# A change to a kernel

A Trainium2 kernel in raw Bass. Each change is traced through the code before it is run; then its result is given, and at the end why.

## The inputs

From the reference program:

~~~python
kernel_name = 'mk_flamingo_gated_d2_seqx_r4_ec4d10'
~~~

The reference program's inputs, by name, type and shape:

~~~text
x: float32 [4, 1024, 256]
ctx_1024: float32 [4, 77, 256]
mask_BxSxS2_bk0: bool [4, 1024, 77]
mask_1x1xSxS2_bk0: bool [1, 1, 1024, 77]
g_xattn: float32 [2]
g_ffn: float32 [2]
L0_xattn_Wq: float32 [256, 256]
L0_xattn_Wk: float32 [256, 256]
L0_xattn_Wv: float32 [256, 256]
L0_ffn_A: float32 [6, 100, 16]
L0_ffn_B: float32 [6, 16, 256]
L0_ffn_w_gate: float32 [256, 6]
L0_ffn_wt_w: float32 [256, 256]
L0_ffn_wt_b: float32 [256]
L0_ffn_wd_w: float32 [256, 256]
L0_ffn_wd_b: float32 [256]
L0_ffn_scale: float32 [1]
L1_xattn_Wv: float32 [16, 16]
L1_xattn_Wk: float32 [16, 16]
L1_xattn_Wq: float32 [16, 16]
L1_xattn_Wo: float32 [256, 256]
L1_xattn_bo: float32 [256]
L1_ffn_g_info: float32 [12, 2, 256]
L1_ffn_W_qkv: float32 [256, 768]
L1_ffn_W_proj: float32 [256, 256]
L1_ffn_b_proj: float32 [256]
~~~

## The kernel

This version passes the check below. Parts that the changes do not touch are left out, as marked.

~~~python
from contextlib import ExitStack
import numpy as np
import concourse.bass as bass
from concourse import mybir
F32 = mybir.dt.float32
BF16 = mybir.dt.bfloat16
U8 = mybir.dt.uint8
ALU = mybir.AluOpType
ACT = mybir.ActivationFunctionType
AX = mybir.AxisListType.X
B, S, C = 4, 1024, 256
KX = 77
# ... lines 13 to 15 left out
P = 128
# ... lines 17 to 20 left out
UNITS = B * 4
# ... lines 22 to 26 left out
NEG_ROW, POS_ROW, MAX_ROW = 96, 97, 98
def build_program(nc, ins, out):
    ctx = ExitStack()
    with ctx:
# ... lines 31 to 34 left out
        X = sb("X", [P, NT, C])
# ... lines 36 to 230 left out
        for m in range(2 * UNITS):
            if half_in(m) is not None:
                TURNS1.append(("half", half_in(m)))
# ... lines 234 to 241 left out
        V2 = R3[:, :].rearrange("p (u k n) -> p u k n", u=UNITS, k=TB)
        On2 = R1[:, :].rearrange("p (k u n) -> p k (u n)", u=UNITS, k=TB)
# ... lines 244 to 247 left out
        QST = [v.bitcast(BF16).rearrange("p (j n) -> p j n", j=4) for v in (R2[:, 0:2048], R2[:, 4096:6144])]
        KST = [v.bitcast(BF16).rearrange("p (j n) -> p j n", j=4) for v in (R2[:, 2048:4096], R2[:, 6144:8192])]
# ... lines 250 to 269 left out
        sm2 = sb("sm2", [P, 936])
# ... lines 271 to 346 left out
        s_mst = [sem(f"max_stacks_loaded{n}") for n in range(2)]
        s_one = sem("max_row_factor_set")
        s_mrw = [sem(f"max_rows_in_dram{n}") for n in range(2)]
        s_row = [sem(f"max_rows_loaded{n}") for n in range(2)]
        s_turn = sem("turn_filled")
        s_tfree = sem("turn_free")
        s_sco = sem("scores2")
        s_sfree = sem("score_bank_free")
        s_pv2 = sem("values2_product")
        s_oe2 = sem("out2_copied")
        s_vst = sem("values_staged")
        s_vpre = sem("value_stage_preset")
        s_rc2 = sem("out2_recip")
        s_avg = sem("registers_averaged")
        s_out = sem("output_written")
        OnT2 = W[:, 0:2048].rearrange("p (u j n) -> p u j n", u=2, j=2)
        SIM_READ, CLS_DONE = 2, 23
        STACK2_DMAS = 14
        QM_ORDER, KM_ORDER, CLS_ROW, MROWS = (0, 0, 1), (0, 1, 0), 48, 50
        MSTACK_DMAS = (12 + 3 * 2 + 4 + 2)
        SCORE_BANKS = [n % 3 for n in range(63)] + [1]
        def score_bank(n):
            return bank(4 + SCORE_BANKS[n])
        def bank_turn(n):
            return next(d for d in range(1, 8) if SCORE_BANKS[n - d] == SCORE_BANKS[n])
        LEAD = 6
        PROLOGUE, left = [("register scores", 0)], list(range(32 - LEAD))
        def add_tiles(n):
            for a in left[:n]:
                PROLOGUE.append(("tile", a))
                if a == 15:
                    PROLOGUE.append(("rows", 0))
            del left[:n]
        add_tiles(2)
        for b in range(B):
            if b + 1 < B:
                PROLOGUE.append(("register scores", b + 1))
            add_tiles(2)
            PROLOGUE.append(("register transposes", b))
            add_tiles(2)
            PROLOGUE.append(("register values", b))
            add_tiles(1)
            PROLOGUE.append(("register sum", b))
# ... lines 390 to 404 stand in the diff
        ROWS1, ROWS0, ROWS1_LAST = flat.index(("rows", 1)), flat.index(("rows", 0)), flat_last.index(("rows", 1))
        def ln_chunk_buf(c):
            return XN[:, c % 2]
        @block.sync
        def _(sp):
            def load_x(b):
                sp.dma_start(X[:, TB * b:TB * b + TB, :],
                             ins["x"][b].rearrange("(i p) c -> p i c", p=P)).then_inc(s_x[b], 16)
            load_x(0)
            for dst, src in ((ctxT, ins["ctxT"]), (wk0, ins["wk0T"]), (wq0, ins["wq0"]), (wv0, ins["wv0T"])):
                sp.dma_start(dst, src.rearrange("(j p) n -> p j n", p=P)).then_inc(s_w0, 16)
            for b in range(1, B):
                load_x(b)
            for b in range(B):
                sp.dma_start(M0[:, b, :], ins["mask0T"][b]).then_inc(s_m0, 16)
            for i, n in enumerate(("g_xattn", "g_ffn")):
                sp.dma_start(graw[:, 2 * i:2 * i + 2],
                             ins[n].rearrange("(a n) -> a n", a=1).to_broadcast([P, 2])).then_inc(s_g, 16)
            sp.dma_start(wg, ins["w_gate"].rearrange("(j p) n -> p j n", p=P)).then_inc(s_wf, 16)
            sp.dma_start(ballT, ins["ballT"].rearrange("(j p) n -> p j n", p=P)).then_inc(s_wf, 16)
            sp.dma_start(wtT, ins["wtT"].rearrange("(j p) n -> p j n", p=P)).then_inc(s_wf, 16)
            sp.dma_start(wdT, ins["wdT"].rearrange("(j p) n -> p j n", p=P)).then_inc(s_wf, 16)
            sp.dma_start(AT[0:NB16, :], ins["AT"]).then_inc(s_wf, 16)
            sp.wait_ge(s_fc, 2)
            sp.dma_start(A1x[1:L, 0:NB16], ins["A1"][1:L, :]).then_inc(s_wf, 16)
            sp.dma_start(BWt[:, :, 96], ins["wt_b"].rearrange("(j p) -> p j", p=P),
                         allow_slow_non_contiguous=True).then_inc(s_wf, 16)
            sp.dma_start(BW[97:98, :], ins["wd_b"].rearrange("(a n) -> a n", a=1)).then_inc(s_wf, 16)
            sp.dma_start(fscale, ins["scale"].rearrange("(a n) -> a n", a=1).to_broadcast([P, 1])).then_inc(s_wf, 16)
            sp.dma_start(wo1[:, :, :], ins["wo1T"].rearrange("(j p) n -> p j n", p=P)).then_inc(s_w1, 16)
            sp.dma_start(wproj[:, :, :], ins["wproj"].rearrange("(j p) n -> p j n", p=P)).then_inc(s_w1, 16)
            sp.dma_start(bo1[:, :], ins["bo1"].rearrange("(a n) -> a n", a=1).to_broadcast([P, C])).then_inc(s_w1, 16)
            sp.dma_start(bp2[:, :], ins["bproj"].rearrange("(a n) -> a n", a=1).to_broadcast([P, C])).then_inc(s_w1, 16)
            for i, n in enumerate(("wv1T", "wk1T", "wq1")):
                for g in range(8):
                    sp.dma_start(w16[16 * g:16 * g + 16, i, :], ins[n]).then_inc(s_w1, 16)
            sp.wait_ge(s_kr, 5)
            sp.dma_start(KXP.rearrange("a (j p) n -> p a j n", p=P), kpart).then_inc(s_kw, 16)
            sp.wait_ge(s_kw, 16)
            sp.wait_ge(s_u, NC)
            sp.wait_ge(s_dl, NC)
            sp.dma_start(M1u, ins["mask1T"]).then_inc(s_m1, 16)
            for n, p in enumerate(K_ORDER):
# ... lines 448 to 463 left out
            for u in range(UNITS):
# ... lines 465 to 477 left out
            for c in range(NC):
                rows = slice(C * (c // 2), C * (c // 2) + C)
                t = slice(512 * (c % 2), 512 * (c % 2) + 512)
                sp.wait_ge(s_ql, c + 1)
                for a in range(3):
                    sp.dma_start(QP[a, rows, t].rearrange("(j p) n -> p j n", p=P), PB2[:, 0, a]).then_inc(s_qw, 16)
                sp.wait_ge(s_kl, c + 1)
                for a in range(3):
                    sp.dma_start(KP[a, rows, t].rearrange("(j p) n -> p j n", p=P), PB2[:, 1, a]).then_inc(s_kw2, 16)
            CRu = CR.rearrange("k b g t -> k (b g) t")
            def load_parts(u, j):
                for dst, parts, order in ((QST[j], QP, Q_ORDER), (KST[j], KP, K_ORDER)):
                    for n, a in enumerate(order):
                        src = parts[a].rearrange("(u j d) t -> u d j t", u=UNITS, d=D)
                        sp.dma_start(dst[16 * n:16 * n + 16], src[u]).then_inc(s_stk[j], 16)
            def load_class_rows(u, j):
                for dst, k in ((QST[j], 0), (KST[j], 2)):
# ... lines 495 to 500 left out
            def load_max_parts(u, j):
                for n, a in enumerate(QM_ORDER):
                    src = QP[a].rearrange("(u g j d) t -> u g d j t", u=UNITS, g=2, d=D)
# ... lines 504 to 507 left out
                for n, a in enumerate(KM_ORDER):
                    src = KP[a].rearrange("(u j d) (h t) -> u h d j t", u=UNITS, d=D, h=2)
# ... lines 510 to 518 left out
                    sp.dma_start(KM[j][v], src[2:4, 512 * t:512 * t + 512].unsqueeze(1)
                                 .to_broadcast([2, 4, 512])).then_inc(s_mst[j], 16)
            def load_max_stacks(u, j):
                load_max_parts(u, j)
                load_max_class_rows(u, j)
            sp.wait_ge(s_qw, 48 * NC)
            sp.wait_ge(s_kw2, 48 * NC)
            sp.wait_ge(s_sim, NC)
            load_max_parts(0, 0)
            sp.wait_ge(s_sc2, CLS_DONE)
            for k in (2, 0, 1, 3):
                for b in range(B):
                    row = TB * (B * k + b)
                    sp.dma_start(CR[k, b].rearrange("g (i n) -> i g n", n=P),
                                 clsT[row:row + TB].unsqueeze(1).to_broadcast([TB, 4, P])
                                 ).then_inc(s_clw if k != 2 else s_clw2, 16)
                if k == 2:
                    sp.wait_ge(s_clw2, 16 * B)
                    sp.dma_start(crow.rearrange("p (b t) -> p b t", b=B),
                                 CR[2, :, 0, :].unsqueeze(0)).then_inc(s_crl, 16)
            sp.wait_ge(s_clw, 16 * 3 * B)
            load_max_class_rows(0, 0)
            load_max_stacks(1, 1)
            def store_row(j, half, filled, stored):
                sp.wait_ge(s_tfree, filled)
                sp.dma_start(MR[half], mro[:, half, :]).then_inc(s_mrw[half], 16)
                sp.wait_ge(s_mrw[half], 16 * stored + 16)
                sp.dma_start(QST[j][MAX_ROW:MAX_ROW + 1, :, 512 * half:512 * half + 512],
                             MR[half].rearrange("(h q) n -> h (q n)", h=4).unsqueeze(0)).then_inc(s_row[half], 16)
            sp.wait_ge(s_rq, B)
            load_parts(0, 0)
            store_row(0, 0, 2 + 17, 0)
            sp.wait_ge(s_one, 1)
            load_class_rows(0, 0)
            load_parts(1, 1)
            sp.wait_ge(s_one, 2)
            load_class_rows(1, 1)
            def body_sp(u, j, last=False, load=True):
                base = 2 + TURNS0 + TURNS * u + 1
                store_row(j, 1, base + (ROWS1_LAST if last else ROWS1), u)
                if load:
                    load_max_stacks(u + 2, j)
                if not last:
                    store_row(1 - j, 0, base + ROWS0, u + 1)
# ... lines 563 to 573 stand in the diff
                             X[:, 4 * c:4 * c + 4, :]).then_inc(s_out, 16)
            sp.wait_ge(s_out, 16 * NC)
        @block.gpsimd
        def _(pool):
            pool.memset(identF[:, :], 0.0).then_inc(s_const, 1)
            pool.memset(blk[:, :], 1.0).then_inc(s_const, 1)
            pool.memset(mhalf[:, :], -0.5).then_inc(s_const, 1)
            pool.memset(masked, 1e-9 * 16.0).then_inc(s_const, 1)
            pool.wait_ge(s_const, 4)
            pool.affine_select(out=identF[:, :], in_=identF[:, :], compare_op=ALU.not_equal, fill=1.0,
                               base=0, pattern=[[-1, P]], channel_multiplier=1).then_inc(s_const, 1)
            pool.wait_ge(s_const, 5)
            pool.tensor_copy(identB[:, :], identF[:, :]).then_inc(s_const, 1)
            pool.affine_select(out=blk[:, :], in_=blk[:, :], compare_op=ALU.is_ge, fill=0.0,
                               base=0, pattern=[[-16, 8]], channel_multiplier=1).then_inc(s_const, 1)
            pool.wait_ge(s_const, 7)
            pool.affine_select(out=blk[:, :], in_=blk[:, :], compare_op=ALU.is_ge, fill=0.0,
                               base=15, pattern=[[16, 8]], channel_multiplier=-1).then_inc(s_const, 1)
            def ln_rstd(k):
                for b in range(B):
                    v = slice(TB * b, TB * b + TB)
                    pool.wait_ge(s_ag, B * k + b + 1)
                    pool.tensor_scalar(rstd[:, v], mv[:, v, 1], LN_EPS, None, ALU.add).then_inc(s_rs, 1)
                    pool.wait_ge(s_rs, 2 * (B * k + b) + 1)
                    pool.tensor_tensor(rstd[:, v], rstd[:, v], mhalf[:, v], ALU.pow).then_inc(s_rs, 1)
            ln_rstd(0)
            pool.memset(A1x[0:L, :], 1.0).then_inc(s_fc, 1)
            pool.wait_ge(s_fc, 1)
            pool.memset(A1x[0:1, 0:97], 0.0).then_inc(s_fc, 1)
            for e in range(E):
                pool.memset(wtie[:, e:e + 1], float(E - e)).then_inc(s_fc, 1)
            ln_rstd(1)
            ln_rstd(2)
            pool.wait_ge(s_w1, 16 * 28)
            pool.wait_ge(s_gt, 1)
            pool.tensor_scalar(bo1[:, :], bo1[:, :], gates[:, 1:2], None, ALU.mult).then_inc(s_gb, 1)
            pool.wait_ge(s_gb, 1)
            for n in range(2 * NC):
                if n >= FIRST:
                    pool.wait_ge(s_pr, n + 1)
                    if n // 2 >= 2:
                        pool.wait_ge(s_pw[n // 2 % 2], 16 * (n // 4))
                    pool.wait_ge(s_pl, n)
                    pool.tensor_copy(PB[:, n // 2 % 2, 1, n % 2], xres[:, n // 2 % 2, n % 2]).then_inc(s_pm, 1)
# ... lines 618 to 625 left out
            pool.memset(regm, 0.0).then_inc(s_c2, 1)
            pool.memset(ones2, 1.0).then_inc(s_c2, 1)
            pool.memset(onesb, 1.0).then_inc(s_c2, 1)
            pool.wait_ge(s_c2, 4)
            for q in range(2):
                v = Rfull[64 * q:64 * q + 64]
                pool.affine_select(out=v, in_=v, compare_op=ALU.not_equal, fill=1.0, base=0,
                                   pattern=[[-REG, 8], [-1, REG]], channel_multiplier=1).then_inc(s_c2, 1)
                pool.wait_ge(s_c2, 5 + q)
            for b in range(B):
                pool.memset(regm[0:REG, TB * b:TB * b + 1], 1.0).then_inc(s_c2, 1)
            ln_rstd(3)
            pool.wait_ge(s_qk, 1)
            pool.wait_ge(s_qc, 3)
            pool.tensor_tensor(qgn, qgn, mhalf[:, 0:2], ALU.pow).then_inc(s_qc, 1)
            pool.tensor_scalar(bp2[:, :], bp2[:, :], gates[:, 3:4], None, ALU.mult).then_inc(s_gb2, 1)
            for c in range(NC):
                pool.wait_ge(s_qm, c + 1)
                pool.tensor_tensor(PB2[:, 0, 2], res2[:, 0], PB2[:, 0, 1], ALU.subtract).then_inc(s_ql, 1)
                pool.wait_ge(s_km, c + 1)
                pool.tensor_tensor(PB2[:, 1, 2], res2[:, 1], PB2[:, 1, 1], ALU.subtract).then_inc(s_kl, 1)
            pool.wait_ge(s_kl, NC)
            pool.wait_ge(s_sim, NC)
            pool.wait_ge(s_kw2, 48 * NC)
            pool.wait_ge(s_qw, 48 * NC)
            for j in range(2):
                pool.memset(VST[j], 0.0).then_inc(s_vpre, 1)
            pool.wait_ge(s_vpre, 2)
            for j in range(2):
                pool.memset(VST[j][:, :, :, D:D + 1], 1.0).then_inc(s_vpre, 1)
            pool.wait_ge(s_vf, NC)
            def stage_values(u, j):
                pool.tensor_copy(VST[j][:, :, :, 0:D].unsqueeze(1),
                                 V2[:, bass.ds(u, 1)].rearrange("p u k (j d) -> p u k j d", j=4)).then_inc(s_vst, 1)
            for j in range(2):
                stage_values(j, j)
            pool.wait_ge(s_vst, 2)
            pool.wait_ge(s_rq, B)
            for j in range(2):
                pool.memset(KST[j][NEG_ROW:MAX_ROW + 1], 1.0).then_inc(s_one, 1)
                pool.wait_ge(s_one, j + 1)
            pool.wait_ge(s_gb2, 1)
            pool.wait_ge(s_xn, 4 * NC)
# ... lines 669 to 678 stand in the diff
            act.activation(gates[:, :], graw, ACT.Tanh).then_inc(s_gt, 1)
            for n, (dst, i, rows, cols) in enumerate(
                    [(kT0[:, j, :], 4 + j, P, 308) for j in range(2)]
                    + [(KW0[:, j, :], 6 + j, P, 308) for j in range(2)]):
                act.wait_ge(s_ks, n + 1)
                act.copy(dst, bank(i)[0:rows, 0:cols]).then_inc(s_ksc, 1)
            for n in range(2):
                act.wait_ge(s_ks, 5 + n)
                act.copy(V0[:, 2 * n:2 * n + 2, :], bank(4 + n)[0:KX, :].rearrange("p (b n) -> p b n", b=2)).then_inc(s_ksc, 1)
            def ln_copy(k, then=lambda c: None):
                for c in range(NC):
                    act.wait_ge(s_tr, NC * k + c + 1)
                    act.copy(XNT[:, :, 512 * c:512 * c + 512],
                             bank(2 * (c % 2), 2).rearrange("p (j t) -> p j t", j=2)).then_inc(s_xt, 1)
                    then(c)
            ln_copy(0)
            for b in range(B):
                act.wait_ge(s_nb0, 3 * b + 3)
                act.activation(P0[:, b, :], bank(4 + 2 * (b % 2), 2)[0:KX, :], ACT.Exp, bias=nb0[:, b:b + 1],
                               scale=1.0 / 16, accum_out=den0[:, b:b + 1]).then_inc(s_e0, 1)
            for j in range(2):
                act.wait_ge(s_fs, j + 1)
                act.copy(BWt[:, j, 0:NB16], bank(4 + j)[:, 0:NB16]).then_inc(s_fsc, 1)
            act.wait_ge(s_fs, 3)
            act.copy(BW[0:97, :], bank(6)[0:97, 0:C]).then_inc(s_fsc, 1)
            def y_copy(c):
                act.wait_ge(s_y, c + 1)
                act.copy(yg[:, 512 * c:512 * c + 512], bank(5 + c % 2)[0:NB16 + E, :]).then_inc(s_yc, 1)
            ln_copy(1, lambda c: y_copy(c - 1) if c >= 1 else None)
            y_copy(NC - 1)
            act.wait_ge(s_k1, 1)
            act.copy(k1T, bank(0, 2).rearrange("p (j n) -> p j n", j=2)[:, :, 0:308]).then_inc(s_k1c, 1)
            act.wait_ge(s_k1, 2)
            act.copy(kpart[:, 0], bank(2, 2).rearrange("p (j n) -> p j n", j=2)[:, :, 0:308]).then_inc(s_k1c, 1)
            for c in range(NC):
                act.wait_ge(s_ot, c + 1)
                act.copy(OHT[:, 512 * c:512 * c + 512], bank(4 + c % 2)[0:98, :]).then_inc(s_otc, 1)
            for c in range(NC):
                v = attn[:, 4 * c:4 * c + 4, :]
                act.wait_ge(s_ad, c + 1)
                act.activation(v, v, ACT.Exp, scale=C ** -0.5).then_inc(s_ae, 1)
            for c in range(NC):
                act.wait_ge(s_at, c + 1)
# ... lines 722 to 762 left out
            for m in range(2 * UNITS):
# ... lines 764 to 772 left out
                if m + 2 < 2 * UNITS:
# ... lines 774 to 779 left out
            act.wait_ge(s_onT, NC)
            for c in range(NC):
                act.wait_ge(s_tr, NC * 4 + c + 1)
                act.copy(XNT[:, :, 512 * c:512 * c + 512],
                         bank(2 * (c % 2), 2).rearrange("p (j t) -> p j t", j=2)).then_inc(s_xt, 1)
            def copy_sums(c):
                act.wait_ge(s_sim, c + 1)
                if c >= 1:
                    act.wait_ge(s_smt, c)
                act.copy(sums, bank(0)).then_inc(s_smc, 1)
            for c in range(NC):
                q = bank(2, 2).rearrange("p (j t) -> p j t", j=2)
                act.wait_ge(s_qp, 3 * c + 1)
                if c >= 2:
                    act.wait_ge(s_sim, c - 1)
                    act.wait_ge(s_qrr, c // 2)
                act.copy(Qf[:, c % 2], q).then_inc(s_qf, 1)
                act.wait_ge(s_qf, c + 1)
                if c >= 1:
                    act.wait_ge(s_qw, 48 * c)
                act.copy(PB2[:, 0, 0], Qf[:, c % 2]).then_inc(s_qh, 1)
                act.activation(Qsq[:, c % 2], Qf[:, c % 2], ACT.Square).then_inc(s_qs, 1)
                act.wait_ge(s_qr, c + 1)
                act.copy(PB2[:, 0, 1], res2[:, 0]).then_inc(s_qm, 1)
                act.wait_ge(s_kf, c + 1)
                if c >= 1:
                    act.wait_ge(s_kw2, 48 * c)
                act.copy(PB2[:, 1, 0], KT[:, :, 512 * c:512 * c + 512]).then_inc(s_kh, 1)
                act.wait_ge(s_krs, c + 1)
                act.copy(PB2[:, 1, 1], res2[:, 1]).then_inc(s_km, 1)
                if c >= 1:
                    copy_sums(c - 1)
            copy_sums(NC - 1)
            act.wait_ge(s_smk, 2 * NC)
            act.activation(rn2, rn2, ACT.Sqrt).then_inc(s_rp, 1)
            for b in range(B):
                act.wait_ge(s_rm, 2 * b + 2)
                if b >= 1:
                    act.wait_ge(s_rpt, b)
                act.activation(Pn, bank(4, 2), ACT.Exp, bias=rnm[:, b:b + 1], scale=0.25,
                               accum_out=rden[:, b:b + 1]).then_inc(s_rex, 1)
                act.wait_ge(s_rpt, b + 1)
                if b >= 1:
# ... lines 823 to 832 stand in the diff
            def copy_out2(u, half):
                act.wait_ge(s_pv2, 16 * u + 8 * half + 10)
# ... lines 835 to 857 stand in the diff
                if c >= 2:
                    act.wait_ge(s_wo, n - 1)
                act.copy(OnT2[:, c % 2], bank(2 * (c % 2), 2).rearrange("p (j t) -> p j t", j=2)).then_inc(s_onc, 1)
        @block.tensor
        def _(pe):
            def keep_warm(i, n):
                for _ in range(n):
                    pe.matmul(bank(i), identB[:, :], identB[:, :].unsqueeze(1).to_broadcast([P, 4, P]),
                              start=True, stop=True)
            pe.wait_ge(s_w0, 64)
            for j in range(2):
                for i in range(2):
                    mm = pe.matmul(bank(4 + j)[:, 0:308], wk0[:, i, P * j:P * j + P], ctxT[:, i, :],
                                   start=(i == 0), stop=(i == 1))
                mm.then_inc(s_ks, 1)
            pe.wait_ge(s_ksc, 2)
            for j in range(2):
                for i in range(2):
                    mm = pe.matmul(bank(6 + j)[:, 0:308], wq0[:, i, P * j:P * j + P], kT0[:, i, :],
                                   start=(i == 0), stop=(i == 1))
                mm.then_inc(s_ks, 1)
            for n in range(2):
                for b in (2 * n, 2 * n + 1):
                    for i in range(2):
                        mm = pe.matmul(bank(4 + n)[0:KX, C * (b % 2):C * (b % 2) + C],
                                       ctxT[:, i, KX * b:KX * b + KX], wv0[:, i, :],
                                       start=(i == 0 and b % 2 == 0), stop=(i == 1), skip_group_check=True)
                mm.then_inc(s_ks, 1)
            def ln_transposes(k, then=lambda c: None):
                pe.wait_ge(s_const, 8)
                for c in range(NC):
                    pe.wait_ge(s_xn, NC * k + c + 1)
                    if NC * k + c >= 2:
                        pe.wait_ge(s_xt, NC * k + c - 1)
                    for j in range(2):
                        for i in range(4):
                            mm = pe.transpose(bank(2 * (c % 2) + j)[:, P * i:P * i + P],
                                              ln_chunk_buf(c)[:, i, P * j:P * j + P], identF[:, :])
                    mm.then_inc(s_tr, 1)
                    then(c)
            def scores0(b):
                pe.wait_ge(s_xt, 2 * b + 2)
                if b < 2:
# ... lines 901 to 1065 left out
            def scores1(m):
# ... lines 1067 to 1071 left out
                for j in range(4):
                    n = 4 * m + j
                    if u + 1 < UNITS:
# ... lines 1075 to 1099 left out
            for m in range(2 * UNITS):
# ... lines 1101 to 1105 left out
                if m + 2 < 2 * UNITS:
                    max_transposes1(m + 2)
            values1(2 * UNITS - 1)
            out_transposes1(2 * UNITS - 2)
            out_transposes1(2 * UNITS - 1)
# ... lines 1111 to 1118 left out
            pe.wait_ge(s_on, 2 * UNITS)
# ... lines 1120 to 1217 left out
                                      identF[:, :])
                mm.then_inc(s_rpt, 1)
            def register_values(b):
                pe.wait_ge(s_rpc, b + 1)
                for j in range(2):
                    for k in range(TB):
                        mm = pe.matmul(bank(6)[64 * j:64 * j + 64, 0:P], PnT[:, k, 64 * j:64 * j + 64],
                                       V2[:, 4 * b + 2 * j:4 * b + 2 * j + 2, k, :],
                                       start=(k == 0), stop=(k == TB - 1))
                mm.then_inc(s_rv, 1)
            def register_sum(b):
                pe.wait_ge(s_rk, 2 * b + 2)
                pe.matmul(bank(7)[0:REG, 0:C], Rsel, omk.rearrange("p j n -> p (j n)"),
                          start=True, stop=True).then_inc(s_rsm, 1)
            def take_turn(n, k):
                pe.wait_ge(s_tfree, n + 1)
                return bank(2 * (k % 2), 2)
            def max_tile(n, k, a, j):
                pl = take_turn(n, k)
                q, h = a // 4, a % 4
                for i in range(2):
                    v = slice(64 * i, 64 * i + MROWS)
                    mm = pe.matmul(pl[:, 512 * i:512 * i + 512], QMH[j][h][v, P * q:P * q + P], KM[j][v, h, :],
                                   start=True, stop=True)
                mm.then_inc(s_turn, 1)
            def max_rows(n, k, half):
                pl = take_turn(n, k)
                pe.transpose(pl[0:16, 0:P], MX[:, half].rearrange("p j q -> p (j q)"), identF[:, :]).then_inc(s_turn, 1)
            def out_turn(n, k, half, seen):
                pl = take_turn(n, k)
                pe.wait_ge(s_oe2, seen)
                for i in range(4):
                    mm = pe.transpose(pl[:, P * i:P * i + P], Oe2[:, half, P * i:P * i + P], identF[:, :])
                mm.then_inc(s_turn, 1)
            def values2(u, s, j):
                half, k = s // 8, s % 8
                pe.wait_ge(s_sfree, 4 + 64 * u + 4 * s + 4)
                if k == 0:
                    pe.wait_ge(s_oe2, 2 * u + half + 1)
                for h in range(4):
                    mm = pe.matmul(bank(7)[32 * h:32 * h + 32, :], VST[j][:, k, h, :], PR[:, s % 2, h, :],
                                   start=(k == 0), stop=(k == TB - 1))
                mm.then_inc(s_pv2, 1)
# ... lines 1261 to 1269 stand in the diff
                k = 0
                def turns(entries, k):
                    for what, arg in entries:
# ... lines 1273 to 1278 stand in the diff
                        k += 1
                    return k
                if not last:
                    pe.wait_ge(s_mst[jn], 16 * MSTACK_DMAS * loads)
                plan = PLAN_LAST if last else PLAN
                for n, s in enumerate(ORDER):
                    us, js = (u, j) if s >= SHIFT else (u + 1, jn)
                    if s < SHIFT and last:
                        break
                    if s == 8:
                        pe.wait_ge(s_row[1], 16 * (u + 1))
# ... lines 1290 to 1311 stand in the diff
            for what, arg in PROLOGUE:
                if what == "register scores":
                    register_scores(arg)
                elif what == "register transposes":
                    register_transposes(arg)
                elif what == "register values":
                    register_values(arg)
                elif what == "register sum":
                    register_sum(arg)
                else:
                    if n == 0:
                        pe.wait_ge(s_mst[0], 16 * MSTACK_DMAS)
                    if what == "tile":
                        max_tile(n, n + 1, arg, 0)
                    else:
                        pe.wait_ge(s_tfree, n + 2)
                        max_rows(n, n + 1, arg)
                    n += 1
            pe.wait_ge(s_one, 2)
            pe.wait_ge(s_stk[0], 16 * STACK2_DMAS)
            pe.wait_ge(s_row[0], 16)
            pe.wait_ge(s_rgn, B)
            for i in range(4 * SHIFT):
                scores2(0, i // 4, i % 4, 0)
                if i < LEAD:
                    max_tile(n + i, n + i + 1, 32 - LEAD + i, 0)
# ... lines 1338 to 1348 stand in the diff
                if c >= 2:
                    pe.wait_ge(s_onc, n - 1)
                for j in range(2):
                    for i in range(4):
                        b, t = c // 2, 4 * (c % 2) + i
                        mm = pe.transpose(bank(2 * (c % 2) + j)[:, P * i:P * i + P],
                                          On2[:, t, C * b + P * j:C * b + P * j + P], identF[:, :])
                mm.then_inc(s_onT, 1)
            transposes2(0)
            for c in range(NC):
                n = NC + c
                if c + 1 < NC:
                    transposes2(c + 1)
                pe.wait_ge(s_onc, n + 1)
                if c >= 2:
                    pe.wait_ge(s_x3, n - 1)
                for i in range(4):
                    o = bank(4 + 2 * (c % 2) + i // 2)[:, C * (i % 2):C * (i % 2) + C]
                    for j in range(2):
                        mm = pe.matmul(o, OnT2[:, c % 2, j, P * i:P * i + P], wproj[:, j, :],
                                       start=(i % 2 == 0 and j == 0), stop=(j == 1), skip_group_check=True)
                mm.then_inc(s_wo, 1)
        @block.vector
        def _(dve):
            def ln_stats(k, before):
                for b in range(B):
                    before(b)
                    for i in range(TB * b, TB * b + TB):
                        dve.bn_stats(stats[:, i, :], X[:, i, :]).then_inc(s_st, 1)
                    for i in range(TB * b, TB * b + TB):
                        dve.wait_ge(s_st, NT * k + i + 1)
                        ins_ = dve.bn_aggr(mv[:, i, :], stats[:, i, :])
                    ins_.then_inc(s_ag, 1)
                    if k == 0 and b >= 1:
                        ln_chunks(k, range(2 * b - 2, 2 * b), lambda c: None)
                    if k >= 1 and b == 2:
                        ln_chunks(k, range(2), lambda c: None)
            def ln_chunks(k, chunks, then):
                for c in chunks:
                    dve.wait_ge(s_rs, 2 * (B * k + c // 2) + 2)
                    if NC * k + c >= 2:
                        before = (0, NC, 2 * NC, 4 * NC)[k]
                        dve.wait_ge(s_tr, before + (2 * (c - 1) if k == 2 and c >= 2 else c - 1))
# ... lines 1392 to 1549 left out
            def maxima1(m, between=lambda: None):
                u, v = m // 2, slice(4 * (m % 2), 4 * (m % 2) + 4)
                reduce1(u, range(v.start, v.start + 2))
                between()
# ... lines 1554 to 1577 left out
            for m in range(2 * UNITS):
                n = half_in(m)
                if m + 2 < 2 * UNITS:
# ... lines 1581 to 1588 left out
            copy_out1(2 * UNITS - 1)
            normalise1(2 * UNITS - 2)
            normalise1(2 * UNITS - 1)
# ... lines 1592 to 1719 left out
            def reduce_tile(n, k, a):
                half, q, h = a // 16, a // 4 % 4, a % 4
                turn_wait(n)
                dve.tensor_reduce(MX[:, half, h, q:q + 1], bank(2 * (k % 2), 2), AX, ALU.max).then_inc(s_tfree, 1)
            def rows_turn(n, k, half):
                turn_wait(n)
                dve.tensor_scalar(mro[:, half, :], bank(2 * (k % 2))[0:16, 0:P], -1.0, None,
                                  ALU.mult).then_inc(s_tfree, 1)
            def normalise2(n, k, u, half):
                O = bank(2 * (k % 2)).rearrange("p (q j d) -> p q j d", q=4, j=4)
                dve.wait_ge(s_tfree, 2 + n)
                turn_wait(n)
                dve.reciprocal(rc2, O[:, :, :, D]).then_inc(s_rc2, 1)
                dve.wait_ge(s_rc2, 2 * u + half + 1 + B)
                dst = On2[:, 4 * half:4 * half + 4, bass.ds(64 * u, 64)].rearrange("p q (j d) -> p q j d", j=4)
                dve.tensor_tensor(dst, O[:, :, :, 0:D], rc2.unsqueeze(3).to_broadcast([P, 4, 4, D]),
                                  ALU.mult).then_inc(s_tfree, 1)
            dve.sem_inc(s_tfree, 2)
            n = 0
            for what, arg in PROLOGUE:
                if what == "register scores":
                    register_maximum(arg)
                elif what == "register values":
                    register_masked(arg)
                elif what == "register sum":
                    register_kept(arg)
                elif what == "tile":
                    reduce_tile(n, n + 1, arg)
                    n += 1
                elif what == "rows":
                    dve.wait_ge(s_rq, B)
                    rows_turn(n, n + 1, arg)
                    n += 1
            for i in range(LEAD):
                reduce_tile(n + i, n + i + 1, 32 - LEAD + i)
            def body_dve(u, last=False):
                base = TURNS0 + TURNS * u
                k = 0
                for step in (PLAN_LAST if last else PLAN):
                    for what, arg in step:
                        if what == "tile":
                            reduce_tile(base + k, k, arg)
                        elif what == "rows":
                            rows_turn(base + k, k, arg)
# ... lines 1764 to 1774 stand in the diff
                                     ALU.add).then_inc(s_avg, 1)
            for c in range(NC):
                dve.wait_ge(s_wo, NC + c + 1)
                dve.wait_ge(s_xb2, c // 2 + 1)
                xs = X[:, 4 * c:4 * c + 4, :]
                dve.scalar_tensor_tensor(xs, bank(4 + 2 * (c % 2), 2).rearrange("p (i n) -> p i n", i=4),
                                         gates[:, 3:4], xs, ALU.mult, ALU.add).then_inc(s_x3, 1)
def kernel(**inputs):
    import numpy as _np
    import concourse.bacc as _bacc
    from concourse import mybir as _mybir
    from concourse.bass_utils import run_bass_kernel_spmd as _run
    i = {k: _np.asarray(v) for k, v in inputs.items()}
    lay = {
        "x": i["x"],
        "ctxT": i["ctx_1024"].transpose(2, 0, 1).reshape(C, B * KX),
        "wk0T": i["L0_xattn_Wk"].T,
        "wq0": i["L0_xattn_Wq"],
        "wv0T": i["L0_xattn_Wv"].T,
        "mask0T": i["mask_BxSxS2_bk0"].transpose(0, 2, 1),
        "mask1T": i["mask_1x1xSxS2_bk0"][0, 0].T,
        "g_xattn": i["g_xattn"],
        "g_ffn": i["g_ffn"],
        "w_gate": i["L0_ffn_w_gate"],
        "ballT": i["L0_ffn_B"].transpose(2, 0, 1).reshape(C, E * R),
        "AT": i["L0_ffn_A"].transpose(0, 2, 1).reshape(E * R, L),
        "A1": i["L0_ffn_A"].transpose(1, 0, 2).reshape(L, E * R),
        "wtT": i["L0_ffn_wt_w"].T,
        "wt_b": i["L0_ffn_wt_b"],
        "wdT": i["L0_ffn_wd_w"].T,
        "wd_b": i["L0_ffn_wd_b"],
        "scale": i["L0_ffn_scale"],
        "wv1T": i["L1_xattn_Wv"].T,
        "wk1T": i["L1_xattn_Wk"].T,
        "wq1": i["L1_xattn_Wq"],
        "wo1T": i["L1_xattn_Wo"].T,
        "bo1": i["L1_xattn_bo"],
        "g_info": i["L1_ffn_g_info"],
        "wqkv": i["L1_ffn_W_qkv"],
        "wproj": i["L1_ffn_W_proj"],
        "bproj": i["L1_ffn_b_proj"],
    }
    nc = _bacc.Bacc("TRN2", target_bir_lowering=False, num_devices=1)
# ... lines 1818 to 1826 left out
~~~

## The check

Each version is built for the chip and then run in the instruction-level simulator with its race detector on. The run must end, and the outputs must be finite and agree with the reference within bounds. A version can fail by a data race, a semaphore race, a deadlock, NaN or inf, wrong values, a read of memory that it has not written, or a refusal by the build. The simulator fills memory that was never written with NaN and refuses most reads of bytes that still belong to an earlier tile.

## Change 1, to the kernel above

~~~diff
--- before.py
+++ after.py
@@ -390,15 +390,15 @@
             add_tiles(1)
         assert not left
         SHIFT = 2
-        SPLIT = True
         ORDER = [(n + SHIFT) % 16 for n in range(16)]
-        PLAN = [[("tile", n)] for n in range(32)] + [[("out", 1)]]
-        PLAN[1].append(("rows", 1))
-        PLAN[19].append(("rows", 0))
-        PLAN[18].append(("out", 0))
+        PLAN = [[("tile", n)] for n in range(32)]
+        PLAN[2].insert(0, ("rows", 1))
+        PLAN[18].insert(0, ("rows", 0))
+        PLAN[20].insert(0, ("out", 0))
+        PLAN[30].insert(0, ("out", 1))
         PLAN_LAST = [[] for _ in range(32)] + [[("out", 1)]]
-        PLAN_LAST[1].append(("rows", 1))
-        PLAN_LAST[18].append(("out", 0))
+        PLAN_LAST[2].append(("rows", 1))
+        PLAN_LAST[20].append(("out", 0))
         TURNS0 = 33
         TURNS = sum(len(x) for x in PLAN)
         flat, flat_last = sum(PLAN, []), sum(PLAN_LAST, [])
@@ -563,11 +563,8 @@
                 if load:
                     sp.wait_ge(s_sco, 64 * (u + 1))
                     load_stacks(u + 2, j)
-            with sp.Fori(0, 7) as i:
-                for j in range(2):
-                    body_sp(2 * i + j, j)
-            body_sp(14, 0, load=False)
-            body_sp(15, 1, last=True, load=False)
+            for u in range(UNITS):
+                body_sp(u, u % 2, last=u + 1 == UNITS, load=u + 2 < UNITS)
             for c in range(NC):
                 sp.wait_ge(s_x3, NC + c + 1)
                 sp.dma_start(out[c // 2].rearrange("(i p) c -> p i c", p=P)[:, 4 * (c % 2):4 * (c % 2) + 4, :],
@@ -669,10 +666,9 @@
             for b in range(B):
                 xs = X[:, TB * b:TB * b + TB, :]
                 pool.tensor_tensor(xs, xs, bp2[:, :].unsqueeze(1).to_broadcast([P, TB, C]), ALU.add).then_inc(s_xb2, 1)
-            with pool.Fori(0, 7) as i:
-                for j in range(2):
-                    pool.wait_ge(s_pv2, 2 + 16 * (2 * i + j + 1))
-                    stage_values(2 * i + j + 2, j)
+            for u in range(UNITS - 2):
+                pool.wait_ge(s_pv2, 2 + 16 * (u + 1))
+                stage_values(u + 2, u % 2)
         @block.scalar
         def _(act):
             act.wait_ge(s_g, 32)
@@ -823,10 +819,12 @@
                     act.wait_ge(s_rv, b)
                 act.copy(PnT, bank(6, 2).rearrange("p (k n) -> p k n", k=TB)).then_inc(s_rpc, 1)
             act.wait_ge(s_rv, B)
-            def exps(u, s):
+            def exps(u, s, between=lambda: None):
                 act.wait_ge(s_pv2, 16 * u + s + 1)
                 for h in range(4):
                     n = 4 * s + h
+                    if h == 3:
+                        between()
                     act.wait_ge(s_sco, 64 * u + n + 1)
                     act.activation(PR[:, s % 2, h, :], score_bank(n), ACT.Exp,
                                    scale=0.25).then_inc(s_sfree, 1)
@@ -835,23 +833,21 @@
                 act.copy(Oe2[:, half, :], bank(7)).then_inc(s_oe2, 1)
             def body_act(u, last=False):
                 for s in ORDER:
+                    def between():
+                        if s in (0, 8):
+                            copy_out2(u, int(s == 0))
                     if s >= SHIFT:
-                        exps(u, s)
+                        exps(u, s, between)
                     elif not last:
-                        exps(u + 1, s)
-                    if s == 8:
-                        copy_out2(u, 0)
-                    if s == 0:
-                        copy_out2(u, 1)
+                        exps(u + 1, s, between)
+                    else:
+                        between()
             act.sem_inc(s_sfree, 4)
             act.sem_inc(s_oe2, 1)
             for s in range(SHIFT):
                 exps(0, s)
-            with act.Fori(0, 7) as i:
-                for j in range(2):
-                    body_act(2 * i + j)
-            body_act(14)
-            body_act(15, last=True)
+            for u in range(UNITS):
+                body_act(u, last=u + 1 == UNITS)
             for c in range(NC):
                 n = NC + c
                 act.wait_ge(s_onT, n + 1)
@@ -1261,9 +1257,12 @@
             def scores2(u, s, h, j):
                 n = 4 * s + h
                 pe.wait_ge(s_sfree, 64 * u + n + 5 - bank_turn(n))
-                pe.matmul(score_bank(n), KST[j][0:MAX_ROW + 1, h, P * (s % 8):P * (s % 8) + P],
-                          QST[j][0:MAX_ROW + 1, h, 512 * (s // 8):512 * (s // 8) + 512],
-                          start=True, stop=True).then_inc(s_sco, 1)
+                for c in range(4):
+                    t = P * (s % 8) + 32 * c
+                    mm = pe.matmul(score_bank(n)[32 * c:32 * c + 32, :], KST[j][0:MAX_ROW + 1, h, t:t + 32],
+                                   QST[j][0:MAX_ROW + 1, h, 512 * (s // 8):512 * (s // 8) + 512],
+                                   start=True, stop=True)
+                mm.then_inc(s_sco, 1)
             def body_pe(u, j, loads, last=False):
                 base = TURNS0 + TURNS * u
                 jn = 1 - j
@@ -1273,6 +1272,8 @@
                         if what == "tile":
                             max_tile(base + k, k, arg, jn)
                         elif what == "rows":
+                            if last:
+                                pe.wait_ge(s_tfree, base + k + 2)
                             max_rows(base + k, k, arg)
                         else:
                             out_turn(base + k, k, arg, 2 * u + 2 + arg)
@@ -1290,22 +1291,20 @@
                     if s == 0:
                         pe.wait_ge(s_stk[jn], 16 * STACK2_DMAS * loads)
                         pe.wait_ge(s_row[0], 16 * (u + 2))
-                    for h in range(4):
+                    for h in range(3):
                         scores2(us, s, h, js)
-                    k = turns(plan[2 * n], k)
-                    if not SPLIT:
-                        k = turns(plan[2 * n + 1], k)
                     if s == 0:
                         values2(u, 15, j)
                     else:
                         if s == 1:
                             pe.wait_ge(s_vst, u + 2)
                         values2(us, s - 1, js)
-                    if SPLIT:
-                        k = turns(plan[2 * n + 1], k)
+                    scores2(us, s, 3, js)
+                    k = turns(plan[2 * n], k)
+                    k = turns(plan[2 * n + 1], k)
                 if last:
                     values2(u, 15, j)
-                turns(plan[32], k)
+                    turns(plan[32], k)
             pe.sem_inc(s_pv2, 2)
             pe.wait_ge(s_qrr, B + 3)
             n = 0
@@ -1338,11 +1337,8 @@
             pe.wait_ge(s_vst, 1)
             for s in range(SHIFT - 1):
                 values2(0, s, 0)
-            with pe.Fori(0, 7) as i:
-                for j in range(2):
-                    body_pe(2 * i + j, j, i + 1 + j)
-            body_pe(14, 0, 8)
-            body_pe(15, 1, 0, last=True)
+            for u in range(UNITS):
+                body_pe(u, u % 2, (u + 1) // 2 + 1, last=u + 1 == UNITS)
             pe.wait_ge(s_avg, 1)
             def transposes2(c):
                 n = NC + c
@@ -1764,11 +1760,8 @@
                         else:
                             normalise2(base + k, k, u, arg)
                         k += 1
-            with dve.Fori(0, 7) as i:
-                for j in range(2):
-                    body_dve(2 * i + j)
-            body_dve(14)
-            body_dve(15, last=True)
+            for u in range(UNITS):
+                body_dve(u, last=u + 1 == UNITS)
             dve.wait_ge(s_tfree, 2 + TURNS0 + TURNS * 15 + 3)
             dve.scalar_tensor_tensor(On2[0:REG, 0, :], On2[0:REG, 0, :], 0.5,
                                      regn.rearrange("p b c -> p (b c)"), ALU.mult,
~~~

### Trace

1. Hunks in order.
 - Plan: `rows 1` at PLAN[2], `rows 0` at PLAN[18], `out 0` at PLAN[20], `out 1` at PLAN[30], each before the step's tile. PLAN has 32 entries, PLAN_LAST 33. SPLIT is gone. Touches TURNS, ROWS0/1, s_tfree.
 - SP, Pool, ACT, PE, DVE: `Fori(0, 7)`, plus two tail bodies on all of them but Pool, becomes Python loops over units.
 - ACT: `between()` puts copy_out2 before the h == 3 exponential (bank 7, Oe2, s_oe2).
 - PE scores2: one matmul becomes four of 32 columns each, in banks 4 to 6, with one increment of s_sco.
 - PE turns: the last body gets an added s_tfree wait.
 - PE body: scores h 0..2, values2, score h 3, then both turn steps; plan[32] only when last.

2. Turn numbering. TURNS = 32 + 4 = 36, and the old count was 33 + 3 = 36. flat is t0, t1, rows1 (k=2), t2..t17 (k=3..18), rows0 (k=19), t18, t19, out0 (k=22), t20..t29, out1 (k=33), t30, t31 (k=35). flat_last is rows1, out0, out1. Base is 33 + 36u, always odd. The prologue uses bank parity n+1, and n+1 at n=33 is even, matching k=0. Adding 36 keeps that. PE and DVE both walk PLAN in the same order with the same k, and the closing DVE wait of `2 + TURNS0 + TURNS * 15 + 3` equals the three last turns. The numbering agrees on both sides.

3. Does max_rows read MX before its tiles are reduced? take_turn waits s_tfree >= n+1; with the initial 2, that means turns up to n-2 are reduced.
 - rows1 at k=2 has turns through base+0 done; tile 31 of unit u is turn base-1 (in the prologue, turn 32). Complete.
 - rows0 at k=19 has turns through k=17 done; t15 is k=16. Complete.
 - Last body: rows1 is k=0 and take_turn covers only base-2, while base-1 is now tile 31 of unit 15. The suspicion is real without more, but `pe.wait_ge(s_tfree, base + k + 2)` requires 2 + base turns, through base-1. That line covers it.
 - Overwrite: t16 (k=17) writes MX half 1 after DVE takes a PE turn later than rows1, and PE matmuls complete in order by the Trainium skill's TensorE page. turn_wait's body is left out; normalise2 and reduce_tile call it unchanged.

4. SP rows. base there is 2+33+36u+1, so `base + ROWS1` (2) means turn k=2 finished, ROWS0=19 likewise, and ROWS1_LAST=0. PE's wait for s_row[1] at s == 8 is n=6; rows1 is issued at n=1. The s_row[0] wait at s == 0 is n=14; rows0 is issued at n=9. For u = 1 to 14, before store_row(j,1) in body u, SP waits s_sco >= 64u in body u-1, reached at s=15 of that PE body. No cycle. Reuse of mro and MR: rows1 of body u+1 is issued by PE after it passed s_row[1] >= 16(u+1); rows0 after s_row[0] >= 16(u+2). Both earlier DMAs have landed.
 load_max_stacks(u+2, j) overwrites stack j, whose last reader, tile 31 of unit u, is turn base-1; rows1's completion is awaited first.

5. Score ring with h=3 after values2. bank_turn: 3 in general; n=63: 2; n=0: 4; n=1: 2; n=2: 4. The wait says exponentials through n - turn are done.
 - First trip, u=0, s=2: scores 8, 9, 10 need exps 5, 6, 7; ACT ran both prologue groups (s_pv2 is 2, needs 1 and 2). values2(0,1) needs exp 7. Score 11 needs exp 8, which needs s_pv2 >= 3: prologue values 0 gives it.
 - s=15: score 63 needs exp 61; ACT's group needs s_pv2 >= 16u+16, i.e. values 13, issued at s=14.
 - s=0 of the next unit: score 1 needs exp 63, whose score was issued at s=15. Score 2 needs exp 62. Nothing waits backwards.
 The score order remains n order, so s_sco counts still name the right bank.

6. Can copy_out2 inside the group deadlock? At s=8 ACT does exps 32, 33, 34 (scores issued first), then waits s_pv2 >= 16u+10: initial 2 plus values 0..7. PE issues values2(7) right after the three scores, needing exp 31 only. Then score 35 needs exp 32. Opens cleanly. At s=0 the wait is 16u+18, values 15, issued after scores 0..2 of unit u+1. `between` closes over s, but is called in the same iteration. In the last body at s=0 the else branch calls it; PE issues values2(15,15) after its break. At s=1 it does nothing.

7. Bank 7 and Oe2. values2(8) is issued at s=9 and waits s_oe2 >= 2u+2, given by initial 1 plus copy (u,0). values2(u+1,0) at s=1 waits 2u+3, given by copy (u,1). out0 at n=10 waits 2u+2; out1 at n=15 waits 2u+3, both already issued. Oe2[:,1] is overwritten in body u+1 only after values 15 of that unit, later on PE than the out1 transposes. DVE's s_rc2 count 2u+half+1+B keeps its order.

8. PR: exps(u,s) needs s_pv2 >= 16u+s+1, i.e. values s-2 done, the last reader of PR[s%2]. values2 needs 4+64u+4s+4, all four exps of s. Unaffected by the move.

9. scores2 split: is it legal and complete? Stationary is 99 rows by 32 columns, t = 128(s%8)+32c, at most 992+32 = 1024. Output partitions 32c..32c+31 hold key t, same layout as the single matmul. start=True clears bits for bank × quadrant written, by the Trainium skill's PSUM page, so the four do not disturb each other; each also has no accumulation. All use the same row span, so different column tiles only, which that page allows in one bank. The increment on the last is sound because matmuls complete in order. The wait on s_sfree precedes all four.

10. Loop constants. loads = (u+1)//2+1: 1, 2, 2, 3 ... 8 at u=14, equal to the old i+1+j and 8. At u=15 it is unused: the start wait is skipped and s == 0 breaks. load = u+2 < 16 is true through 13, as before. Pool stages u=0..13 after all values of u, and `s_vst >= u+2` covers unit u+1. Inside load_stacks some lines are left out; its pieces already took plain integers in the prologue.
 Semaphore reuse: s_stk[j] is refilled after s_sco 64(u+1), beyond PE's wait for unit u; s_mst[j] after rows1 of body u, beyond the wait in body u-1.

11. End: the final DVE wait has all turns, s_avg then releases transposes2 into banks 0..3, and bank 7's last copy precedes out1. Every suspicion closed. The riskiest access is the last body's MX transpose one turn after tile 31, held by the added `base + k + 2` wait; second is the column split of scores2. The forecast is a pass.

Verdict before the run: it passes the check (chance of passing: 88 in 100).

### Result

The version passed the check. It also gave the right result on a Trainium2 chip.

## Why change 1 passed

A near version failed with a data race:

~~~text
RaceCondition: Single-core race (core 0)
READ(sm2) without proper synchronization with prior op WRITE(sm2) which is DVE instruction #1549, but this READ is only synchronized with DVE instructions through #1548.
Prior Instruction I-19337 : DVE TensorReduce wait:S[turn_filled]>=573 out=[dt.float32@sm2_set+759:[[936, 128], [1, 1]]] in=[dt.float32@ps_set+1024:[[4096, 128], [1, 1024]]] op=AluOpType.max axis=AxisListType.X  update:S[turn_free]++1
[cut]
~~~

From that version to this one:

~~~diff
--- before.py
+++ after.py
@@ -1273,4 +1273,6 @@
                             max_tile(base + k, k, arg, jn)
                         elif what == "rows":
+                            if last:
+                                pe.wait_ge(s_tfree, base + k + 2)
                             max_rows(base + k, k, arg)
                         else:
~~~

The tight place is the last body's `rows 1` turn. The new PLAN ends with tile 31, so the turn just before `base` in unit 15 is a `tensor_reduce` into MX. There `base` is 33 + 36·15 = 573 and `rows 1` is k = 0. `take_turn` waits for s_tfree >= 574. With the initial 2, that covers turns 0 to 571 and leaves out turn 572, tile 31. The added `pe.wait_ge(s_tfree, base + k + 2)` asks for 575, so turn 572 is reduced before the transpose reads MX.

The near version lacks only that wait. Its message names a DVE TensorReduce waiting for turn_filled>=573, which fits turn 572, writing sm2. It says that the read is synchronized only through DVE instruction #1548, one short of #1549. The message does not print the reader; likely it is the PE transpose in `max_rows`.

In the passing kernel `[[("out", 1)]]` closed PLAN, so tile 31 was turn `base - 2`, which `take_turn` already covers. Bodies before the last put `rows 1` at k = 2, where the same wait reaches turn `base`. The rule comes from the code's counts and the message: a cross-engine read needs a wait that covers its last writer.

The trace in hindsight. The forecast was right. Step 3 decided it: it found that in the last body `take_turn` covers only `base - 2` while tile 31 is `base - 1`, and closed this with the added wait. Recounted, 574 against 575 bears it out, and the near version's race is exactly that gap. Step 3 leans on `turn_wait`, whose body is left out, and step 10 on the left-out part of `load_stacks`. The result settles both for the simulator. The 32-column split of step 9 and the interleaved copies of steps 6 and 7 also ran clean, and the chip gave the right result.

To carry over. When a change reorders a shared turn sequence whose wait covers only turns up to n-2, check each reader of the reduced data against the turn directly before it, across the body boundary and in the shortened last body.
